# A change to a kernel

A Trainium2 kernel in raw Bass. Each change is traced through the code before it is run; then its result is given, and at the end why.

## The inputs

The reference program's inputs, by name, type and shape:

~~~text
x: float32 [16, 256, 256]
ctx_2048: float32 [16, 256, 512]
mask_BxS2_if0: int32 [16, 256]
mask_BxS2_fk1: float32 [16, 256]
g_xattn: float32 [2]
g_ffn: float32 [2]
L0_xattn_W_in: float32 [256, 256]
L0_xattn_b_in: float32 [256]
L0_xattn_g_res: float32 [256]
L0_xattn_g_init: float32 [512]
L0_ffn_cn_w1: float32 [256, 256]
L0_ffn_cn_b1: float32 [256]
L0_ffn_cn_w2: float32 [256, 128]
L0_ffn_cn_b2: float32 [128]
L0_ffn_cn_w3: float32 [128, 64]
L0_ffn_cn_b3: float32 [64]
L0_ffn_cn_w4: float32 [64, 1]
L0_ffn_cn_b4: float32 [1]
L0_ffn_gc_w1: float32 [256, 128]
L0_ffn_gc_b1: float32 [128]
L0_ffn_gc_w2: float32 [128, 64]
L0_ffn_gc_b2: float32 [64]
L0_ffn_gc_w3: float32 [64, 1]
L0_ffn_gc_b3: float32 [1]
L0_ffn_adaptive_range: float32 [1]
L1_xattn_W_src: float32 [512, 512]
L1_xattn_b_src: float32 [512]
L1_xattn_W_tgt: float32 [256, 256]
L1_xattn_b_tgt: float32 [256]
L1_xattn_W_out: float32 [256, 512]
L1_xattn_b_out: float32 [256]
L1_ffn_U1: float32 [256, 64]
L1_ffn_V1: float32 [64, 1024]
L1_ffn_b1: float32 [1024]
L1_ffn_U2: float32 [1024, 64]
L1_ffn_V2: float32 [64, 256]
L1_ffn_b2: float32 [256]
~~~

## The kernel

This version passes the check below. Parts that the changes do not touch are left out, as marked.

~~~python
import math
from contextlib import ExitStack
import numpy as np
import concourse.bass as bass
from concourse import mybir
F32 = mybir.dt.float32
F32R = mybir.dt.float32r
I32 = mybir.dt.int32
BF16 = mybir.dt.bfloat16
ALU = mybir.AluOpType
ACT = mybir.ActivationFunctionType
P = 128
B, S, D, DC = 16, 256, 256, 512
TILES = B * S // P
TS = S // P
DK = D // P
FK = DC // P
GROUP = 512
GT = GROUP // P
NG = B * S // GROUP
HEADS, HD = 8, 32
QH = 4
# ... lines 23 to 29 stand in the diff
DT = -math.log(-math.expm1(LOGP))
# ... lines 31 to 39 stand in the diff
    eng.wait_ge(sem, count)
def need_alone(eng, sem, count, passed):
    if isinstance(count, int):
        return need(eng, sem, count)
    eng.wait_ge(sem, count)
    eng.sem_inc(passed, 1)
# ... lines 46 to 59 left out
def build(nc, x, ctx_in, lens, mask, g_xattn, g_ffn, w_in, b_in, g_res, g_init,
# ... lines 61 to 66 left out
    with ExitStack() as whole:
        def sb(name, shape, dt=F32, stack=whole):
            return stack.enter_context(nc.sbuf_tensor(name, shape, dt))
        def sem(name):
            return whole.enter_context(nc.semaphore(name))
        bank = [whole.enter_context(nc.psum_tensor(f"bank{i}", [P, 512], F32)) for i in range(8)]
        x_sb = sb("x_sb", [P, TILES, D])
        mu = sb("mu", [P, TILES])
        rstd = sb("rstd", [P, TILES])
        ident = sb("ident", [P, P])
# ... lines 77 to 81 left out
        gates = sb("gates", [P, 4])
# ... lines 83 to 91 left out
        k_gt = sb("k_gt", [P, 1])
        k_one = sb("k_one", [P, 1])
        wsrcT = sb("wsrcT", [P, FK, 2 * D])
        wtgtT = sb("wtgtT", [P, DK, D])
        woutT = sb("woutT", [P, 2 * DK, D])
        bk_col = sb("bk_col", [P, DK])
        bq_col = sb("bq_col", [P, DK])
        u1_sb = sb("u1_sb", [P, DK, 2 * RANK])
        v1_sb = sb("v1_sb", [P, F // P, P])
        b1_col = sb("b1_col", [P, F // P])
        u2_sb = sb("u2_sb", [P, F // P, RANK])
        v2_sb = sb("v2_sb", [P, D])
        n_st = sb("n_st", [P, TS, 6])
# ... lines 105 to 124 stand in the diff
            a_st = [sb(f"a_st{s}", [P, TS, 6], F32, st) for s in range(2)]
            a_mv = [sb(f"a_mv{s}", [P, TS, 2], F32, st) for s in range(2)]
# ... lines 127 to 130 left out
            a_u = [sb(f"a_u{s}", [P, TS, D], F32, st) for s in range(2)]
# ... lines 132 to 158 stand in the diff
            cw4_col = sb("cw4_col", [D // 4, 1], F32, st)
            cw4 = sb("cw4", [D // 4, P], F32, st)
            cb1 = sb("cb1", [P, DK], F32, st)
            cb2 = sb("cb2", [P, 1], F32, st)
            cb3 = sb("cb3", [D // 4, 1], F32, st)
            cb4 = sb("cb4", [P, 1], F32, st)
            gw1 = sb("gw1", [P, DK, D // 2], F32, st)
            gw2 = sb("gw2", [P, D // 4], F32, st)
            gw3_col = sb("gw3_col", [D // 4, 1], F32, st)
            gw3 = sb("gw3", [D // 4, P], F32, st)
# ... lines 169 to 190 stand in the diff
            c_inv = [sb(f"c_inv{h}", [P, TS, QH], F32, st) for h in range(2)]
        with ExitStack() as st:
            d_xn = [sb(f"d_xn{s}", [P, GT, D], F32, st) for s in range(2)]
# ... lines 194 to 203 left out
        s_hit, s_cnt, s_end, s_patch = (sem("hits_ready"), sem("hit_counts_in_psum"), sem("ends_ready"),
                                        sem("patches_ready"))
        s_winT_ps, s_winT = sem("w_inT_in_psum"), sem("w_inT_ready")
        s_wT_ps, s_wT = sem("weightT_in_psum"), sem("weightT_copied")
        s_gate, s_scaled = sem("gates_ready"), sem("weights_scaled")
        s_passed = sem("waits_passed")
# ... lines 210 to 217 left out
        a_nbn, a_nstat, a_npre, a_next = (sem("a_" + n) for n in (
            "next_bn", "next_moments", "next_chain", "next_stats_ready"))
        b_xn_ok, b_xT_ps, b_o_ok = sem("b_xn_ready"), sem("b_xnT_in_psum"), sem("b_state_ready")
        b_ps = [sem(f"b_layer{i}_in_psum") for i in range(1, 5)]
        b_ok = [sem(f"b_layer{i}_ready") for i in range(1, 5)]
        b_gps, b_gok, b_kbok = sem("b_global_in_psum"), sem("b_global_ready"), sem("b_offset_ready")
        b_mid, b_upd = sem("b_update_chain"), sem("b_cycle_done")
        b_back, b_x2 = sem("b_result_in_psum"), sem("b_x_updated")
        b_nbn, b_nstat, b_npre, b_next = (sem("b_" + n) for n in (
            "next_bn", "next_moments", "next_chain", "next_stats_ready"))
        c_ctx_in = [sem(f"c_ctx_in{s}") for s in range(2)]
        c_xn_ok, c_ctxT_ps, c_ctxT_ok, c_xnT_ps, c_xnTq_ok, c_xnT_ok = (sem("c_" + n) for n in (
            "xn_ready", "ctxT_in_psum", "ctxT_copied", "xnT_in_psum", "xnTq_copied", "xnT_copied"))
        c_k_ps, c_k_ok, c_q_ps, c_q_ok, c_v_ps, c_vraw, c_v_ok = (sem("c_" + n) for n in (
            "kT_in_psum", "kT_ready", "qT_in_psum", "qT_ready", "v_in_psum", "v_biased", "v_ready"))
        c_k_split, c_qhi_ok, c_qlo_ok, c_stack_in = (sem("c_" + n) for n in (
            "k_parts_ready", "q_high_ready", "q_low_ready", "stacks_in"))
# ... lines 235 to 289 left out
        WT_BANKS = len(weight_turns) // 4
# ... lines 291 to 296 left out
        def _(sp):
            sp.dma_start(lens_i[:], lens).then_inc(s_lens, 16)
            for dst, src in loads_a:
                sp.dma_start(dst, src, allow_slow_non_contiguous=True).then_inc(s_wa, 16)
            sp.dma_start(a_ctx[0][:], ctx_dram[0]).then_inc(a_ctx_in[0], 16)
            sp.dma_start(a_ctx[1][:], ctx_dram[1]).then_inc(a_ctx_in[1], 16)
            for dst, src in loads_c:
                sp.dma_start(dst, src, allow_slow_non_contiguous=True).then_inc(s_wc, 16)
            for q in range(4):
                sp.dma_start(x_sb[:, q * TILES // 4:(q + 1) * TILES // 4, :].rearrange("p (b k) d -> p b k d", k=TS),
                             x_dram[q * B // 4:(q + 1) * B // 4].rearrange("b p k d -> p b k d")).then_inc(s_x_in, 16)
            for dst, src in loads_d:
                sp.dma_start(dst, src, allow_slow_non_contiguous=True).then_inc(s_wd, 16)
            sp.wait_ge(s_wT, WT_BANKS)
            for dst, src in loads_b:
                sp.dma_start(dst, src, allow_slow_non_contiguous=True).then_inc(s_wb, 16)
            def stream_a(b, s):
                if isinstance(b, int) and b < 2:
                    return
                need(sp, a_u_ok, b - 1)
# ... lines 317 to 327 stand in the diff
                for c, (first, step) in enumerate(((Q_HI, K_HI - Q_HI), (Q_LO, K_HI - Q_LO), (Q_HI, K_LO - Q_HI))):
                    for j in range(QH):
                        sp.dma_start(
# ... lines 331 to 347 left out
        def _(pool):
# ... lines 349 to 361 left out
            def next_stats(b, s, tiles, mv, tmp, nstat, npre, nnext, count):
                need_alone(pool, nstat, count, s_passed)
                nc.gpsimd.tensor_scalar(tmp[:], mv[:, :, 1], LN_EPS, None, ALU.add).then_inc(npre, 1)
                nc.gpsimd.tensor_copy(mu[:, bass.ds(tiles * b, tiles)], mv[:, :, 0]).then_inc(nnext, 1)
                need(pool, npre, count)
                nc.gpsimd.tensor_tensor(rstd[:, bass.ds(tiles * b, tiles)], tmp[:],
                                        neg_half[:, 0:tiles], ALU.pow).then_inc(nnext, 1)
# ... lines 369 to 379 left out
            def bias_a(b):
                need(pool, a_xs_ok, b + 1)
                xb = x_sb[:, bass.ds(TS * b, TS), :]
                nc.gpsimd.tensor_tensor(xb, xb, bin_b[:].unsqueeze(1).to_broadcast([P, TS, D]),
                                        ALU.add).then_inc(a_xb, 1)
# ... lines 385 to 388 left out
            def body_a(b, s):
                if not beyond(b + 2, B):
                    scales_a(b + 2, s)
                if not is_first(b):
                    next_stats(b - 1, 1 - s, TS, n_mv[1 - s], n_tmp[1 - s], a_nstat, a_npre, a_next, b)
                if not is_last(b, B):
# ... lines 395 to 404 stand in the diff
                nc.gpsimd.tensor_tensor(xb, xb, bout_b[:].unsqueeze(1).to_broadcast([P, TS, D]),
                                        ALU.add).then_inc(c_xb, 1)
            def split_k(b):
                need_alone(pool, c_k_ok, b + 1, s_passed)
                need_alone(pool, c_stack_in, 16 * STACK_DMAS * b, s_passed)
                nc.gpsimd.tensor_copy(c_parts[:, K_HI, :, :], c_kT[:]).then_inc(c_k_split, 1)
                need(pool, c_k_split, 2 * b + 1)
                nc.gpsimd.tensor_tensor(c_parts[:, K_LO, :, :], c_kT[:], c_parts[:, K_HI, :, :].bitcast(F32),
                                        ALU.subtract).then_inc(c_k_split, 1)
            def split_q(b):
                need(pool, c_qhi_ok, b + 1)
                nc.gpsimd.tensor_tensor(c_parts[:, Q_LO, :, :], c_qT[:], c_parts[:, Q_HI, :, :].bitcast(F32),
                                        ALU.subtract).then_inc(c_qlo_ok, 1)
            def body_c(b, s):
                if not is_last(b, B):
                    split_k(b + 1)
                    split_q(b + 1)
                    bias_c(b + 1)
# ... lines 423 to 430 stand in the diff
                need(pool, d_xn_ok, n + 1)
                xb = x_sb[:, bass.ds(GT * n, GT), :]
                nc.gpsimd.tensor_tensor(xb, xb, b2_b[:].unsqueeze(1).to_broadcast([P, GT, D]),
                                        ALU.add).then_inc(d_xb, 1)
            over_pairs(pool, NG, bias_d)
        @block.scalar
        def _(act):
# ... lines 438 to 442 left out
            for t in range(WT_BANKS):
                raw, _, f, turned = weight_turns[4 * t]
                act.wait_ge(s_wT_ps, t + 1)
                rows = 512 // turned.shape[2]
# ... lines 447 to 451 left out
            for c in range(DK):
                op = nc.scalar.activation(winT[:, c, :], bank[6][:, c * D:(c + 1) * D], ACT.Copy,
                                          scale=gres_col[:, c:c + 1])
            op.then_inc(s_winT, 1)
            def decays_a(b, s):
                need(act, a_ctx_in[s], 8 * (b - s) + 16)
                need(act, a_scale, b - 1)
                for k in range(TS):
                    op = nc.scalar.activation(a_junk[s][k][:], a_ctx[s][:, k, :], ACT.Square,
                                              accum_out=a_ssq[s][:, k:k + 1])
# ... lines 462 to 465 left out
            def turned_a(b, s):
                need(act, a_xsT_ps, b + 1)
                need(act, a_out_ps, b - 1)
                nc.scalar.copy(a_xsT[s][:].rearrange("p c t -> p (c t)"), bank[s][:]).then_inc(a_xsT_ok, 1)
# ... lines 470 to 476 left out
            turned_a(0, 0)
# ... lines 478 to 541 stand in the diff
                nc.scalar.copy(c_xnT[s][:], c_xnTq[:]).then_inc(c_xnT_ok, 1)
            def exps_c(b, hg, tc):
# ... lines 544 to 546 left out
                for j in range(QH):
                    op = nc.scalar.activation(c_p[hg][:, tc, j, :], c_s[hg][:, tc, j, :], ACT.Exp,
                                              bias=c_nmx[hg][:, tc, j:j + 1], scale=SCALE,
                                              accum_out=c_sum[hg][:, tc, j:j + 1])
# ... lines 551 to 561 left out
            def body_c(b, s):
# ... lines 563 to 577 left out
                if ahead:
                    xnTq_c(b + 2)
# ... lines 580 to 593 stand in the diff
            act.wait_ge(c_nstat, B)
# ... lines 595 to 619 left out
        def _(pe):
# ... lines 621 to 658 left out
            def mix_a(b, s):
# ... lines 660 to 663 left out
                for k in range(TS):
                    dst = bank[2 + s][:, k * D:(k + 1) * D]
# ... lines 666 to 677 left out
            pe.wait_ge(s_wb, 16 * len(loads_b))
# ... lines 679 to 792 stand in the diff
                need(pe, c_stack_in, 16 * STACK_DMAS * (b + 1))
# ... lines 794 to 837 left out
            def body_c(b, s):
# ... lines 839 to 858 left out
                if ahead:
# ... lines 860 to 874 stand in the diff
            update_c(B - 1, 1, 1)
# ... lines 876 to 938 left out
        def _(dve):
# ... lines 940 to 1026 left out
            def finish_a(b, s):
# ... lines 1028 to 1030 left out
                v.scalar_tensor_tensor(xb, bank[2 + s][:], gates[:, 0:1], xb, ALU.mult, ALU.add).then_inc(a_x1, 1)
                next_moments(b, s, a_nbn, a_nstat, a_next, a_x1)
            def body_a(b, s):
# ... lines 1034 to 1036 left out
                    moments_a(b + 2, s)
                if not is_first(b):
# ... lines 1039 to 1050 stand in the diff
            v.tensor_copy(gw3[:], gw3_col[:].to_broadcast([D // 4, P])).then_inc(s_vconst, 1)
            v.tensor_scalar(cb4[:], cb4[:], 0.5, None, ALU.mult).then_inc(s_vconst, 1)
            v.tensor_scalar(gb3[:], gb3[:], 0.5, None, ALU.mult).then_inc(s_vconst, 1)
            v.tensor_scalar(k_tt[:], arange[:], sgn[:], 0.3, ALU.mult, ALU.mult).then_inc(s_vconst, 1)
# ... lines 1055 to 1115 stand in the diff
                for k in range(TS):
                    op = v.tensor_scalar(c_xn[s][:, k, :], x_sb[:, bass.ds(TS * b + k, 1), :].rearrange("p o d -> p (o d)"),
# ... lines 1118 to 1120 left out
            def neg_c(b, s):
                v.tensor_scalar(c_neg[s][:], mask_b[:, bass.ds(b, 1), :].rearrange("p o t -> p (o t)"), 0.0, MASKED,
                                ALU.is_equal, ALU.mult).then_inc(c_neg_ok, 1)
            def biased(dst, src_bank, col, b, ps, ok, used, use_count):
                need(dve, ps, b + 1)
                need(dve, used, use_count)
                for m in range(DK):
                    op = v.scalar_tensor_tensor(dst[:, m, :], src_bank[:, m * S:(m + 1) * S], col[:, m:m + 1],
# ... lines 1129 to 1138 stand in the diff
                    op = v.tensor_scalar(c_v[s][:, k, :], c_v[s][:, k, :],
                                         mask_col[:, bass.ds(b, 1), k], None, ALU.mult)
                op.then_inc(c_v_ok, 1)
# ... lines 1142 to 1177 left out
            def body_c(b, s):
# ... lines 1179 to 1191 left out
                if not last:
                    v_c(b + 1, 1 - s)
                probsT_c(b, 0)
# ... lines 1195 to 1206 stand in the diff
            dve.wait_ge(c_next, 2 * B)
# ... lines 1208 to 1272 left out
~~~

## The check

Each version is built for the chip and then run in the instruction-level simulator with its race detector on. The run must end, and the outputs must be finite and agree with the reference within bounds. A version can fail by a data race, a semaphore race, a deadlock, NaN or inf, wrong values, a read of memory that it has not written, or a refusal by the build. The simulator fills memory that was never written with NaN and refuses most reads of bytes that still belong to an earlier tile.

## Change 1, to the kernel above

~~~diff
--- before.py
+++ after.py
@@ -23,7 +23,9 @@
 F = 1024
 RANK = 64
 CYCLES = 3
-ITEMS = 4 * CYCLES
+LANES = 4
+ROUND = LANES * CYCLES
+ITEMS = NG * CYCLES
 LN_EPS = 1e-5
 RMS_EPS = 1e-5
 LOGP = -0.001
@@ -31,9 +33,22 @@
 SCALE = 1.0 / math.sqrt(HD)
 PARTS = 4
 Q_LO, Q_HI, K_HI, K_LO = range(PARTS)
+GCOL = 8
 V_EARLY = 6
 STACK_DMAS = 3 * QH
 MASKED = -1e30
+def item_at(slot):
+    r, m = divmod(slot, ROUND + 1)
+    return r * ROUND + m if slot >= 0 and m < ROUND and r < NG // LANES else None
+def group_of(m):
+    return m // ROUND * LANES + m % LANES
+def first_slot(n):
+    return n // LANES * (ROUND + 1) + n % LANES
+def globals_at(slot):
+    return [(n, slot - first_slot(n) - 1) for n in range(NG) if 0 <= slot - first_slot(n) - 1 < 3]
+def global_slots_before(slot):
+    return sum(1 for t in range(slot) if globals_at(t))
+SLOTS = first_slot(NG - 1) + ROUND + 1
 def need(eng, sem, count):
     if isinstance(count, int) and count <= 0:
         return
@@ -105,20 +120,6 @@
         n_mv = [sb(f"n_mv{s}", [P, TS, 2]) for s in range(2)]
         n_tmp = [sb(f"n_tmp{s}", [P, TS]) for s in range(2)]
         with ExitStack() as st:
-            lens_i = sb("lens_i", [B, S], I32, st)
-            ones_row = sb("ones_row", [B, S], F32, st)
-            iota_row = sb("iota_row", [P, S], F32, st)
-            winT = sb("winT", [P, DK, D], F32, st)
-            ginit_b = sb("ginit_b", [P, D], F32, st)
-            bin_b = sb("bin_b", [P, D], F32, st)
-            lens_f = sb("lens_f", [B, S], F32, st)
-            bound = sb("bound", [B, S], F32, st)
-            wrap = sb("wrap", [B, S], F32, st)
-            boundT = sb("boundT", [P, TS, B], F32, st)
-            hit = [[sb(f"hit{s}{j}", [P, S], BF16, st) for j in range(TS)] for s in range(2)]
-            bmask = [sb(f"bmask{s}", [P, S], F32, st) for s in range(2)]
-            ones_full = sb("ones_full", [P, S], F32, st)
-            win_raw = sb("win_raw", [P, DK, D], F32, st)
             a_ctx = [sb(f"a_ctx{s}", [P, TS, DC], F32, st) for s in range(2)]
             a_junk = [[sb(f"a_junk{s}{k}", [P, DC], F32, st) for k in range(TS)] for s in range(2)]
             a_ssq = [sb(f"a_ssq{s}", [P, TS], F32, st) for s in range(2)]
@@ -132,27 +133,33 @@
             a_z = [sb(f"a_z{s}", [P, TS, S], F32, st) for s in range(2)]
             a_e = [sb(f"a_e{s}", [P, TS, S], F32, st) for s in range(2)]
             a_mT = [sb(f"a_mT{s}", [P, TS, S], F32, st) for s in range(2)]
+            winT = sb("winT", [P, DK, D], F32, st)
+            ginit_b = sb("ginit_b", [P, D], F32, st)
+            bin_b = sb("bin_b", [P, D], F32, st)
             patches_b = sb("patches_b", [P, B, S], F32, st)
+            ones_row = sb("ones_row", [B, S], F32, st)
+            iota_row = sb("iota_row", [P, S], F32, st)
+            lens_i = sb("lens_i", [B, S], I32, st)
+            lens_f = sb("lens_f", [B, S], F32, st)
+            bound = sb("bound", [B, S], F32, st)
+            wrap = sb("wrap", [B, S], F32, st)
+            boundT = sb("boundT", [P, TS, B], F32, st)
+            hit = [[sb(f"hit{s}{j}", [P, S], BF16, st) for j in range(TS)] for s in range(2)]
+            bmask = [sb(f"bmask{s}", [P, S], F32, st) for s in range(2)]
+            ones_full = sb("ones_full", [P, S], F32, st)
+            win_raw = sb("win_raw", [P, DK, D], F32, st)
             wsrc_raw = sb("wsrc_raw", [P, FK, DC], F32, st)
             wtgt_raw = sb("wtgt_raw", [P, DK, D], F32, st)
             wout_raw = sb("wout_raw", [P, DK, 2 * D], F32, st)
         with ExitStack() as st:
-            b_o = [sb(f"b_o{g}", [P, DK, GROUP], F32, st) for g in range(4)]
-            b_h1 = [sb(f"b_h1{g}", [P, DK, GROUP], F32, st) for g in range(4)]
-            b_h2 = [sb(f"b_h2{g}", [P, GROUP], F32, st) for g in range(4)]
-            b_h3 = [sb(f"b_h3{g}", [D // 4, GROUP], F32, st) for g in range(4)]
-            b_xn = [sb(f"b_xn{g}", [P, GT, D], F32, st) for g in range(4)]
-            b_tt = [sb(f"b_tt{g}", [P, GROUP], F32, st) for g in range(4)]
+            b_o = [sb(f"b_o{g}", [P, DK, GROUP], F32, st) for g in range(LANES)]
+            b_h1 = [sb(f"b_h1{g}", [P, DK, GROUP], F32, st) for g in range(LANES)]
+            b_h2 = [sb(f"b_h2{s}", [P, GROUP], F32, st) for s in range(2)]
+            b_h3 = [sb(f"b_h3{s}", [D // 4, GROUP], F32, st) for s in range(2)]
+            b_tt = [sb(f"b_tt{s}", [P, GROUP], F32, st) for s in range(2)]
             b_t0 = [sb(f"b_t0{s}", [P, GROUP], F32, st) for s in range(2)]
             b_t1 = [sb(f"b_t1{s}", [P, GROUP], F32, st) for s in range(2)]
-            b_sum = sb("b_sum", [P, DK, 8], F32, st)
-            b_g1 = sb("b_g1", [P, 8], F32, st)
-            b_g2 = sb("b_g2", [D // 4, 8], F32, st)
-            b_gt = sb("b_gt", [P, 8], F32, st)
-            b_kb = sb("b_kb", [P, 8], F32, st)
-            b_st = [sb(f"b_st{g}", [P, GT, 6], F32, st) for g in range(4)]
-            b_mv = [sb(f"b_mv{g}", [P, GT, 2], F32, st) for g in range(4)]
-            b_tmp = [sb(f"b_tmp{g}", [P, GT], F32, st) for g in range(4)]
+            b_xn = [sb(f"b_xn{g}", [P, GT, D], F32, st) for g in range(LANES)]
             cw1 = sb("cw1", [P, DK, D], F32, st)
             cw2 = sb("cw2", [P, DK, D // 2], F32, st)
             cw3 = sb("cw3", [P, D // 4], F32, st)
@@ -169,22 +176,31 @@
             gb1 = sb("gb1", [P, 1], F32, st)
             gb2 = sb("gb2", [D // 4, 1], F32, st)
             gb3 = sb("gb3", [P, 1], F32, st)
+            b_sum = sb("b_sum", [P, DK, 2 * LANES], F32, st)
+            b_g1 = sb("b_g1", [P, 2 * LANES], F32, st)
+            b_g2 = sb("b_g2", [D // 4, 2 * LANES], F32, st)
+            b_gt = sb("b_gt", [P, 2 * LANES], F32, st)
+            b_kb = sb("b_kb", [P, 2 * LANES], F32, st)
+            b_st = [sb(f"b_st{g}", [P, GT, 6], F32, st) for g in range(LANES)]
+            b_mv = [sb(f"b_mv{g}", [P, GT, 2], F32, st) for g in range(LANES)]
+            b_tmp = [sb(f"b_tmp{g}", [P, GT], F32, st) for g in range(LANES)]
         with ExitStack() as st:
+            c_s = [sb(f"c_s{h}", [P, TS, QH, S], F32, st) for h in range(2)]
+            c_p = [sb(f"c_p{h}", [P, TS, QH, S], F32, st) for h in range(2)]
+            c_pT = [sb(f"c_pT{h}", [P, QH, TS * S], F32, st) for h in range(2)]
+            c_xnT = [sb(f"c_xnT{s}", [P, DK, S], F32, st) for s in range(2)]
+            c_upT = [sb(f"c_upT{s}", [P, DK, S], F32, st) for s in range(2)]
+            c_neg = [sb(f"c_neg{s}", [P, S], F32, st) for s in range(2)]
+            c_stack = [None, sb("c_stack1", [3 * HD, 2, QH, DK, S], F32R, st)]
+            c_stack[0] = sb("c_stack0", [3 * HD, 2, QH, DK, S], F32R, st)
             c_ctx = [sb(f"c_ctx{s}", [P, TS, DC], F32, st) for s in range(2)]
             c_ctxT = [sb(f"c_ctxT{s}", [P, FK, S], F32, st) for s in range(2)]
             c_xn = [sb(f"c_xn{s}", [P, TS, D], F32, st) for s in range(2)]
-            c_xnT = [sb(f"c_xnT{s}", [P, DK, S], F32, st) for s in range(2)]
             c_xnTq = sb("c_xnTq", [P, DK, S], F32, st)
             c_kT = sb("c_kT", [P, DK, S], F32, st)
             c_qT = sb("c_qT", [P, DK, S], F32, st)
             c_parts = sb("c_parts", [P, PARTS, DK, S], F32R, st)
-            c_stack = [sb(f"c_stack{s}", [3 * HD, 2, QH, DK, S], F32R, st) for s in range(2)]
             c_v = [sb(f"c_v{s}", [P, TS, D], F32, st) for s in range(2)]
-            c_upT = [sb(f"c_upT{s}", [P, DK, S], F32, st) for s in range(2)]
-            c_neg = [sb(f"c_neg{s}", [P, S], F32, st) for s in range(2)]
-            c_s = [sb(f"c_s{h}", [P, TS, QH, S], F32, st) for h in range(2)]
-            c_p = [sb(f"c_p{h}", [P, TS, QH, S], F32, st) for h in range(2)]
-            c_pT = [sb(f"c_pT{h}", [P, QH, TS * S], F32, st) for h in range(2)]
             c_mx = [sb(f"c_mx{h}", [P, TS, QH], F32, st) for h in range(2)]
             c_nmx = [sb(f"c_nmx{h}", [P, TS, QH], F32, st) for h in range(2)]
             c_sum = [sb(f"c_sum{h}", [P, TS, QH], F32, st) for h in range(2)]
@@ -317,11 +333,13 @@
                 need(sp, a_ssqd, b - 1)
                 sp.dma_start(a_ctx[s][:], ctx_dram[b]).then_inc(a_ctx_in[s], 16)
             over_pairs(sp, B, stream_a)
-            need(sp, b_nstat, NG)
+            sp.wait_ge(b_o_ok, 1)
             def stream_c(b, s):
                 need(sp, c_ctxT_ps, 2 * (b - 1))
                 sp.dma_start(c_ctx[s][:], ctx_dram[b]).then_inc(c_ctx_in[s], 16)
             def stack_c(b, s):
+                if isinstance(b, int) and b == 1:
+                    sp.wait_ge(b_nstat, NG)
                 need_alone(sp, c_k_split, 2 * b + 2, s_passed)
                 need_alone(sp, c_qlo_ok, b + 1, s_passed)
                 need_alone(sp, c_s_ps, 2 * (b - 1), s_passed)
@@ -395,10 +413,10 @@
                     bias_a(b + 1)
             over_pairs(pool, B, body_a)
             next_stats(B - 1, 1, TS, n_mv[1], n_tmp[1], a_nstat, a_npre, a_next, B)
-            pool.sem_inc(b_next, 2 * 4)
-            with pool.Fori(0, 2) as half:
-                for g in range(4):
-                    next_stats(4 * half + g, g, GT, b_mv[g], b_tmp[g], b_nstat, b_npre, b_next, 4 * half + g + 1)
+            def stats_b(n):
+                next_stats(n, n % LANES, GT, b_mv[n % LANES], b_tmp[n % LANES], b_nstat, b_npre, b_next, n + 1)
+            for n in range(NG - 2):
+                stats_b(n)
             def bias_c(b):
                 need(pool, c_xn_ok, b + 1)
                 xb = x_sb[:, bass.ds(TS * b, TS), :]
@@ -423,8 +441,10 @@
                 if not is_first(b):
                     next_stats(b - 1, 1 - s, TS, n_mv[1 - s], n_tmp[1 - s], c_nstat, c_npre, c_next, b)
             split_k(0)
+            split_q(0)
             bias_c(0)
-            split_q(0)
+            stats_b(NG - 2)
+            stats_b(NG - 1)
             over_pairs(pool, B, body_c)
             next_stats(B - 1, 1, TS, n_mv[1], n_tmp[1], c_nstat, c_npre, c_next, B)
             def bias_d(n, s):
@@ -478,64 +498,78 @@
             over_pairs(act, B, body_a)
             act.wait_ge(a_out_ps, B)
             act.wait_ge(s_wb, 16 * len(loads_b))
-            def layer_b(layer, half, m):
-                if not 0 <= m < ITEMS:
+            def layer_b(layer, slot):
+                m = item_at(slot)
+                if m is None:
                     return
-                g = m % 4
-                act.wait_ge(b_ps[layer - 1], ITEMS * half + m + 1)
+                g, u = m % LANES, m % 2
+                act.wait_ge(b_ps[layer - 1], m + 1)
                 if layer == 1:
                     for c in range(DK):
                         op = nc.scalar.activation(b_h1[g][:, c, :], bank[2 * g + c][:], ACT.Gelu,
                                                   bias=cb1[:, c:c + 1])
                 elif layer == 2:
-                    op = nc.scalar.activation(b_h2[g][:], bank[2 * g][:], ACT.Gelu, bias=cb2[:])
+                    op = nc.scalar.activation(b_h2[u][:], bank[2 * g][:], ACT.Gelu, bias=cb2[:])
                 elif layer == 3:
-                    op = nc.scalar.activation(b_h3[g][:], bank[2 * g + 1][0:D // 4, :], ACT.Gelu, bias=cb3[:])
+                    op = nc.scalar.activation(b_h3[u][:], bank[2 * g + 1][0:D // 4, :], ACT.Gelu, bias=cb3[:])
                 else:
-                    op = nc.scalar.activation(b_tt[g][:], bank[2 * g][:], ACT.Tanh, bias=cb4[:], scale=0.5)
+                    need(act, b_upd, m - 1)
+                    op = nc.scalar.activation(b_tt[u][:], bank[2 * g][:], ACT.Tanh, bias=cb4[:], scale=0.5)
                 op.then_inc(b_ok[layer - 1], 1)
-            def global_b(step, half):
-                act.wait_ge(b_gps, 3 * half + step + 1)
-                if step == 0:
-                    op = nc.scalar.activation(b_g1[:], bank[1][:, 0:8], ACT.Gelu, bias=gb1[:], scale=1.0 / S)
-                elif step == 1:
-                    op = nc.scalar.activation(b_g2[:], bank[3][0:D // 4, 0:8], ACT.Gelu, bias=gb2[:])
-                else:
-                    op = nc.scalar.activation(b_gt[:], bank[5][:, 0:8], ACT.Tanh, bias=gb3[:], scale=0.5)
+            def turned_b(n):
+                g = n % LANES
+                act.wait_ge(b_xT_ps, n + 1)
+                for c in range(DK):
+                    for q in range(2):
+                        op = nc.scalar.activation(
+                            b_o[g][:, c, q * S:(q + 1) * S], bank[2 * g + c][:, q * S:(q + 1) * S],
+                            ACT.Copy, accum_out=b_sum[:, c, 2 * g + q:2 * g + q + 1])
+                op.then_inc(b_o_ok, 1)
+            def globals_b(slot):
+                work = globals_at(slot)
+                if not work:
+                    return
+                src = bank[2 * (item_at(slot - 1) % LANES) + 1]
+                act.wait_ge(b_gps, global_slots_before(slot) + 1)
+                for n, layer in work:
+                    two = slice(2 * (n % LANES), 2 * (n % LANES) + 2)
+                    ps = slice(GCOL * layer, GCOL * layer + 2)
+                    if layer == 0:
+                        op = nc.scalar.activation(b_g1[:, two], src[:, ps], ACT.Gelu, bias=gb1[:], scale=1.0 / S)
+                    elif layer == 1:
+                        op = nc.scalar.activation(b_g2[:, two], src[0:D // 4, ps], ACT.Gelu, bias=gb2[:])
+                    else:
+                        op = nc.scalar.activation(b_gt[:, two], src[:, ps], ACT.Tanh, bias=gb3[:], scale=0.5)
                 op.then_inc(b_gok, 1)
             act.wait_ge(s_vconst, 8)
-            with act.Fori(0, 2) as half:
-                for g in range(4):
-                    act.wait_ge(b_xT_ps, 4 * half + g + 1)
-                    for c in range(DK):
-                        for q in range(2):
-                            op = nc.scalar.activation(
-                                b_o[g][:, c, q * S:(q + 1) * S], bank[2 * g + c][:, q * S:(q + 1) * S],
-                                ACT.Copy, accum_out=b_sum[:, c, 2 * g + q:2 * g + q + 1])
-                    op.then_inc(b_o_ok, 1)
-                for m in range(ITEMS + 3):
-                    layer_b(4, half, m - 3)
-                    layer_b(3, half, m - 2)
-                    if 1 <= m <= 3:
-                        global_b(m - 1, half)
-                    layer_b(2, half, m - 1)
-                    layer_b(1, half, m)
-            act.wait_ge(b_nstat, NG)
+            for n in range(LANES):
+                turned_b(n)
+            def slot_b(slot):
+                layer_b(4, slot - 3)
+                layer_b(3, slot - 2)
+                for n in range(LANES, NG):
+                    if slot == first_slot(n):
+                        turned_b(n)
+                layer_b(2, slot - 1)
+                globals_b(slot)
+                layer_b(1, slot)
+            for slot in range(SLOTS - 2):
+                slot_b(slot)
             act.wait_ge(s_wc, 16 * len(loads_c))
-            def ctxT_c(b, s, h):
+            def ctxT_c(b, s, h, src=4):
                 need(act, c_ctxT_ps, 2 * b + 2 - h)
                 need(act, c_v_ps, b - 1)
                 nc.scalar.copy(c_ctxT[s][:, 2 * h:2 * h + 2, :].rearrange("p c t -> p (c t)"),
-                               bank[4 + h][:]).then_inc(c_ctxT_ok, 1)
+                               bank[src + h][:]).then_inc(c_ctxT_ok, 1)
             def high_q(b):
                 need(act, c_q_ok, b + 1)
                 need(act, c_stack_in, 16 * STACK_DMAS * b)
                 nc.scalar.copy(c_parts[:, Q_HI, :, :], c_qT[:]).then_inc(c_qhi_ok, 1)
-            def xnTq_c(b):
+            def xnTq_c(b, src=5):
                 need(act, c_xnT_ps, b + 1)
                 need(act, c_q_ps, b)
                 need(act, c_xnT_ok, b)
-                nc.scalar.copy(c_xnTq[:].rearrange("p c t -> p (c t)"), bank[5][:]).then_inc(c_xnTq_ok, 1)
+                nc.scalar.copy(c_xnTq[:].rearrange("p c t -> p (c t)"), bank[src][:]).then_inc(c_xnTq_ok, 1)
             def xnT_c(b, s):
                 need(act, c_xnTq_ok, b + 1)
                 need(act, c_out_ps, b - 1)
@@ -580,14 +614,16 @@
                     ctxT_c(b + 2, s, 0)
                 update_c(b, s, 0)
                 exps_c(b, 1, 1)
-            ctxT_c(0, 0, 1)
-            ctxT_c(0, 0, 0)
-            xnTq_c(0)
+            ctxT_c(0, 0, 1, 0)
+            ctxT_c(0, 0, 0, 0)
+            xnTq_c(0, 2)
+            slot_b(SLOTS - 2)
+            high_q(0)
+            ctxT_c(1, 1, 1, 2)
+            act.wait_ge(b_nstat, NG)
             xnT_c(0, 0)
-            high_q(0)
-            ctxT_c(1, 1, 1)
-            xnTq_c(1)
-            ctxT_c(1, 1, 0)
+            ctxT_c(1, 1, 0, 3)
+            xnTq_c(1, 0)
             over_pairs(act, B, body_c)
             probsT_c(B - 1, 1)
             update_c(B - 1, 1, 1)
@@ -679,114 +715,122 @@
             pe.wait_ge(s_vconst, 8)
             pe.wait_ge(s_wT, WT_BANKS)
             pe.wait_ge(a_x1, B)
-            def layer_b(layer, half, m):
-                if not 0 <= m < ITEMS:
+            def layer_b(layer, slot):
+                m = item_at(slot)
+                if m is None:
                     return
-                g, n = m % 4, ITEMS * half + m
+                g, u = m % LANES, m % 2
                 lo, hi = bank[2 * g], bank[2 * g + 1]
                 if layer == 1:
-                    if m < 4:
-                        pe.wait_ge(b_o_ok, 4 * half + g + 1)
+                    if m % ROUND < LANES:
+                        pe.wait_ge(b_o_ok, group_of(m) + 1)
                     else:
-                        pe.wait_ge(b_upd, n - 3)
+                        pe.wait_ge(b_upd, m - LANES + 1)
                     for h in range(DK):
                         for c in range(DK):
                             op = mm((lo, hi)[h][:], cw1[:, c, h * P:(h + 1) * P], b_o[g][:, c, :],
                                     start=c == 0, stop=c == DK - 1)
                 elif layer == 2:
-                    pe.wait_ge(b_ok[0], n + 1)
+                    pe.wait_ge(b_ok[0], m + 1)
                     for c in range(DK):
                         op = mm(lo[:], cw2[:, c, :], b_h1[g][:, c, :], start=c == 0, stop=c == DK - 1)
                 elif layer == 3:
-                    pe.wait_ge(b_ok[1], n + 1)
-                    op = mm(hi[0:D // 4, :], cw3[:], b_h2[g][:], start=True, stop=True)
+                    pe.wait_ge(b_ok[1], m + 1)
+                    need(pe, b_gok, global_slots_before(slot + 2))
+                    op = mm(hi[0:D // 4, :], cw3[:], b_h2[u][:], start=True, stop=True)
                 else:
-                    pe.wait_ge(b_ok[2], n + 1)
-                    op = mm(lo[:], cw4[:], b_h3[g][:], start=True, stop=True)
+                    pe.wait_ge(b_ok[2], m + 1)
+                    op = mm(lo[:], cw4[:], b_h3[u][:], start=True, stop=True)
                 op.then_inc(b_ps[layer - 1], 1)
-            def global_b(step, half):
-                if step == 0:
-                    pe.wait_ge(b_o_ok, 4 * half + 4)
-                    pe.wait_ge(b_ok[0], ITEMS * half + 1)
-                    for c in range(DK):
-                        op = mm(bank[1][:, 0:8], gw1[:, c, :], b_sum[:, c, :], start=c == 0, stop=c == DK - 1)
-                elif step == 1:
-                    pe.wait_ge(b_ok[0], ITEMS * half + 2)
-                    pe.wait_ge(b_gok, 3 * half + 1)
-                    op = mm(bank[3][0:D // 4, 0:8], gw2[:], b_g1[:], start=True, stop=True)
-                else:
-                    pe.wait_ge(b_ok[0], ITEMS * half + 3)
-                    pe.wait_ge(b_gok, 3 * half + 2)
-                    op = mm(bank[5][:, 0:8], gw3[:], b_g2[:], start=True, stop=True)
+            def globals_b(slot):
+                work = globals_at(slot)
+                if not work:
+                    return
+                dst = bank[2 * (item_at(slot - 1) % LANES) + 1]
+                need(pe, b_gok, global_slots_before(slot))
+                for n, layer in work:
+                    two = slice(2 * (n % LANES), 2 * (n % LANES) + 2)
+                    ps = slice(GCOL * layer, GCOL * layer + 2)
+                    if layer == 0:
+                        for c in range(DK):
+                            op = mm(dst[:, ps], gw1[:, c, :], b_sum[:, c, two], start=c == 0, stop=c == DK - 1)
+                    elif layer == 1:
+                        op = mm(dst[0:D // 4, ps], gw2[:], b_g1[:, two], start=True, stop=True)
+                    else:
+                        op = mm(dst[:, ps], gw3[:], b_g2[:, two], start=True, stop=True)
                 op.then_inc(b_gps, 1)
-            def back_b(half, g):
-                pe.wait_ge(b_upd, ITEMS * half + ITEMS - 4 + g + 1)
+            def turn_b(n):
+                g = n % LANES
+                pe.wait_ge(b_xn_ok, n + 1)
+                need(pe, b_x2, n - LANES + 1)
+                for c in range(DK):
+                    for k in range(GT):
+                        op = nc.tensor.transpose(bank[2 * g + c][:, k * P:(k + 1) * P],
+                                                 b_xn[g][:, k, c * P:(c + 1) * P], ident[:])
+                op.then_inc(b_xT_ps, 1)
+            def back_b(n):
+                g = n % LANES
+                pe.wait_ge(b_upd, n // LANES * ROUND + ROUND - LANES + g + 1)
                 for k in range(GT):
                     for c in range(DK):
                         op = nc.tensor.transpose(
                             bank[2 * g + k // 2][:, (k % 2) * D + c * P:(k % 2) * D + (c + 1) * P],
                             b_o[g][:, c, k * P:(k + 1) * P], ident[:])
                 op.then_inc(b_back, 1)
-            with pe.Fori(0, 2) as half:
-                for g in range(4):
-                    pe.wait_ge(b_xn_ok, 4 * half + g + 1)
-                    pe.wait_ge(b_x2, 4 * half + g + 1)
-                    for c in range(DK):
-                        for k in range(GT):
-                            op = nc.tensor.transpose(bank[2 * g + c][:, k * P:(k + 1) * P],
-                                                     b_xn[g][:, k, c * P:(c + 1) * P], ident[:])
-                    op.then_inc(b_xT_ps, 1)
-                for m in range(ITEMS + 3):
-                    layer_b(4, half, m - 3)
-                    if 2 <= m <= 4:
-                        pe.wait_ge(b_gok, 3 * half + m - 1)
-                    layer_b(3, half, m - 2)
-                    layer_b(2, half, m - 1)
-                    if 1 <= m <= 3:
-                        global_b(m - 1, half)
-                    layer_b(1, half, m)
-                    if m >= ITEMS:
-                        back_b(half, m - ITEMS)
-                back_b(half, 3)
-            pe.wait_ge(b_x2, NG + 4)
-            def ctxT_c(b, s, h):
+            def slot_b(slot):
+                layer_b(4, slot - 3)
+                for n in range(LANES, NG):
+                    if slot == first_slot(n):
+                        turn_b(n)
+                layer_b(3, slot - 2)
+                for n in range(NG):
+                    if slot == first_slot(n) + ROUND:
+                        back_b(n)
+                layer_b(2, slot - 1)
+                globals_b(slot)
+                layer_b(1, slot)
+            for n in range(LANES):
+                turn_b(n)
+            for slot in range(SLOTS - 2):
+                slot_b(slot)
+            def ctxT_c(b, s, h, dst=4):
                 need(pe, c_ctx_in[s], 8 * (b - s) + 16)
                 need(pe, (c_vraw, c_q_ok)[h], b)
                 for c in range(2):
                     for k in range(TS):
                         f = 2 * h + c
-                        op = nc.tensor.transpose(bank[4 + h][:, c * S + k * P:c * S + (k + 1) * P],
+                        op = nc.tensor.transpose(bank[dst + h][:, c * S + k * P:c * S + (k + 1) * P],
                                                  c_ctx[s][:, k, f * P:(f + 1) * P], ident[:])
                 op.then_inc(c_ctxT_ps, 1)
-            def k_c(b, s):
+            def k_c(b, s, dst=4):
                 need(pe, c_ctxT_ok, 2 * b + 2)
                 for m in range(DK):
                     for f in range(FK):
-                        op = mm(bank[4][:, m * S:(m + 1) * S], wsrcT[:, f, m * P:(m + 1) * P],
+                        op = mm(bank[dst][:, m * S:(m + 1) * S], wsrcT[:, f, m * P:(m + 1) * P],
                                 c_ctxT[s][:, f, :], start=f == 0, stop=f == FK - 1)
                 op.then_inc(c_k_ps, 1)
-            def xnT_c(b, s):
+            def xnT_c(b, s, dst=5):
                 need(pe, c_xn_ok, b + 1)
                 need(pe, c_ctxT_ok, 2 * b + 1)
                 for c in range(DK):
                     for k in range(TS):
-                        op = nc.tensor.transpose(bank[5][:, c * S + k * P:c * S + (k + 1) * P],
+                        op = nc.tensor.transpose(bank[dst][:, c * S + k * P:c * S + (k + 1) * P],
                                                  c_xn[s][:, k, c * P:(c + 1) * P], ident[:])
                 op.then_inc(c_xnT_ps, 1)
-            def v_c(b, s, first_part, last_part):
+            def v_c(b, s, first_part, last_part, dst=4):
                 if first_part == 0:
                     need(pe, c_k_ok, b + 1)
                 for part in range(first_part, last_part):
                     k, f = divmod(part, FK)
-                    op = mm(bank[4][:, k * D:(k + 1) * D], c_ctxT[s][:, f, k * P:(k + 1) * P],
+                    op = mm(bank[dst][:, k * D:(k + 1) * D], c_ctxT[s][:, f, k * P:(k + 1) * P],
                             wsrcT[:, f, D:2 * D], start=f == 0, stop=f == FK - 1)
                 if last_part == TS * FK:
                     op.then_inc(c_v_ps, 1)
-            def q_c(b, s):
+            def q_c(b, s, dst=5):
                 need(pe, c_xnTq_ok, b + 1)
                 for m in range(DK):
                     for c in range(DK):
-                        op = mm(bank[5][:, m * S:(m + 1) * S], wtgtT[:, c, m * P:(m + 1) * P],
+                        op = mm(bank[dst][:, m * S:(m + 1) * S], wtgtT[:, c, m * P:(m + 1) * P],
                                 c_xnTq[:, c, :], start=c == 0, stop=c == DK - 1)
                 op.then_inc(c_q_ps, 1)
             def scores_c(b, s, hg):
@@ -860,15 +904,26 @@
                     xnT_c(b + 2, s)
                     ctxT_c(b + 2, s, 0)
                 update_c(b, s, 0)
-            ctxT_c(0, 0, 1)
-            ctxT_c(0, 0, 0)
-            k_c(0, 0)
-            xnT_c(0, 0)
-            v_c(0, 0, 0, TS * FK)
-            q_c(0, 0)
-            ctxT_c(1, 1, 1)
-            xnT_c(1, 1)
-            ctxT_c(1, 1, 0)
+            pe.wait_ge(b_x2, LANES + 1)
+            ctxT_c(0, 0, 1, 0)
+            ctxT_c(0, 0, 0, 0)
+            pe.wait_ge(b_x2, LANES + 2)
+            xnT_c(0, 0, 2)
+            slot_b(SLOTS - 2)
+            k_c(0, 0, 3)
+            q_c(0, 0, 0)
+            slot_b(SLOTS - 1)
+            pe.wait_ge(c_ctxT_ok, 2)
+            for part in range(TS * FK):
+                k, f = divmod(part, FK)
+                op = mm(bank[1][:, k * D:(k + 1) * D], c_ctxT[0][:, f, k * P:(k + 1) * P],
+                        wsrcT[:, f, D:2 * D], start=f == 0, stop=f == FK - 1)
+            op.then_inc(c_v_ps, 1)
+            ctxT_c(1, 1, 1, 2)
+            ctxT_c(1, 1, 0, 3)
+            xnT_c(1, 1, 0)
+            pe.wait_ge(b_x2, NG)
+            pe.wait_ge(c_xnTq_ok, 2)
             over_pairs(pe, B, body_c)
             probsT_c(B - 1, 1)
             out_begin(B - 1, 1)
@@ -1039,12 +1094,25 @@
                     finish_a(b - 1, 1 - s)
                 if not is_last(b, B):
                     operands_a(b + 1, 1 - s)
+            def rows(t, count):
+                return x_sb[:, bass.ds(t, count), :].rearrange("p k d -> p (k d)")
+            def xn_b(n):
+                need(dve, b_xT_ps, n - LANES + 1)
+                for k in range(GT):
+                    t = GT * n + k
+                    op = v.tensor_scalar(b_xn[n % LANES][:, k, :], rows(t, 1), mu[:, t:t + 1], rstd[:, t:t + 1],
+                                         ALU.subtract, ALU.mult)
+                op.then_inc(b_xn_ok, 1)
             dve.wait_ge(s_x_in, 16 * 4)
             moments_a(0, 0)
             moments_a(1, 1)
             normalise_a(0, 0)
             operands_a(0, 0)
             over_pairs(dve, B, body_a)
+            dve.wait_ge(s_wT, WT_BANKS)
+            dve.wait_ge(a_next, 2 * LANES * GT // TS)
+            for n in range(LANES):
+                xn_b(n)
             finish_a(B - 1, 1)
             dve.wait_ge(s_wb, 16 * len(loads_b))
             v.tensor_copy(cw4[:], cw4_col[:].to_broadcast([D // 4, P])).then_inc(s_vconst, 1)
@@ -1055,61 +1123,60 @@
             v.tensor_scalar(k_gt[:], arange[:], sgn[:], 0.7, ALU.mult, ALU.mult)
             v.tensor_scalar(k_one[:], sgn[:], 0.1, None, ALU.mult).then_inc(s_vconst, 1)
             dve.wait_ge(s_vconst, 8)
-            dve.wait_ge(s_wT, WT_BANKS)
             dve.wait_ge(a_next, 2 * B)
-            dve.sem_inc(b_x2, 4)
-            def cycle_b(half, m):
-                g, n = m % 4, ITEMS * half + m
-                dve.wait_ge(b_ok[3], n + 1)
+            def cycle_b(slot):
+                m = item_at(slot)
+                if m is None:
+                    return
+                g, u, n = m % LANES, m % 2, group_of(m)
+                if m % ROUND < LANES:
+                    two = slice(2 * g, 2 * g + 2)
+                    dve.wait_ge(b_gok, global_slots_before(first_slot(n) + 3) + 1)
+                    v.tensor_scalar(b_kb[:, two], b_gt[:, two], k_gt[:], k_one[:], ALU.mult, ALU.add)\
+                        .then_inc(b_kbok, 1)
+                    dve.wait_ge(b_kbok, n + 1)
+                dve.wait_ge(b_ok[3], m + 1)
                 for q in range(2):
-                    tq = b_tt[g][:, q * S:(q + 1) * S]
+                    tq = b_tt[u][:, q * S:(q + 1) * S]
                     op = v.tensor_scalar(tq, tq, k_tt[:], b_kb[:, 2 * g + q:2 * g + q + 1], ALU.mult, ALU.add)
                 op.then_inc(b_mid, 1)
-                dve.wait_ge(b_mid, 2 * n + 1)
-                v.tensor_tensor(b_t0[m % 2][:], b_tt[g][:], b_o[g][:, 1, :], ALU.mult)
-                v.tensor_tensor(b_t1[m % 2][:], b_tt[g][:], b_o[g][:, 0, :], ALU.mult).then_inc(b_mid, 1)
-                dve.wait_ge(b_mid, 2 * n + 2)
-                v.tensor_tensor(b_o[g][:, 0, :], b_o[g][:, 0, :], b_t0[m % 2][:], ALU.add)
-                v.tensor_tensor(b_o[g][:, 1, :], b_o[g][:, 1, :], b_t1[m % 2][:], ALU.subtract).then_inc(b_upd, 1)
-            def rows(t, count):
-                return x_sb[:, bass.ds(t, count), :].rearrange("p k d -> p (k d)")
-            def x_b(half, g):
-                n = 4 * half + g
+                dve.wait_ge(b_mid, 2 * m + 1)
+                v.tensor_tensor(b_t0[u][:], b_tt[u][:], b_o[g][:, 1, :], ALU.mult)
+                v.tensor_tensor(b_t1[u][:], b_tt[u][:], b_o[g][:, 0, :], ALU.mult).then_inc(b_mid, 1)
+                dve.wait_ge(b_mid, 2 * m + 2)
+                v.tensor_tensor(b_o[g][:, 0, :], b_o[g][:, 0, :], b_t0[u][:], ALU.add)
+                v.tensor_tensor(b_o[g][:, 1, :], b_o[g][:, 1, :], b_t1[u][:], ALU.subtract).then_inc(b_upd, 1)
+            def x_b(n):
                 dve.wait_ge(b_back, n + 1)
                 for h in range(2):
                     xh = rows(GT * n + 2 * h, 2)
-                    op = v.scalar_tensor_tensor(xh, bank[2 * g + h][:], gates[:, 1:2], xh, ALU.mult, ALU.add)
+                    op = v.scalar_tensor_tensor(xh, bank[2 * (n % LANES) + h][:], gates[:, 1:2], xh,
+                                                ALU.mult, ALU.add)
                 op.then_inc(b_x2, 1)
-            with dve.Fori(0, 2) as half:
-                for g in range(4):
-                    for k in range(GT):
-                        t = GT * (4 * half + g) + k
-                        op = v.tensor_scalar(b_xn[g][:, k, :], rows(t, 1), mu[:, bass.ds(t, 1)],
-                                             rstd[:, bass.ds(t, 1)], ALU.subtract, ALU.mult)
-                    op.then_inc(b_xn_ok, 1)
-                dve.wait_ge(b_gok, 3 * half + 3)
-                v.tensor_scalar(b_kb[:], b_gt[:], k_gt[:], k_one[:], ALU.mult, ALU.add).then_inc(b_kbok, 1)
-                dve.wait_ge(b_kbok, half + 1)
-                for m in range(ITEMS):
-                    cycle_b(half, m)
-                    if m >= ITEMS - 2:
-                        x_b(half, m - ITEMS + 2)
-                x_b(half, 2)
-                x_b(half, 3)
-                for g in range(4):
-                    n = 4 * half + g
-                    need_alone(dve, b_x2, 4 + n + 1, s_passed)
-                    for k in range(GT):
-                        op = v.bn_stats(b_st[g][:, k, :], rows(GT * n + k, 1))
-                    op.then_inc(b_nbn, 1)
-                for g in range(4):
-                    n = 4 * half + g
-                    need_alone(dve, b_nbn, n + 1, s_passed)
-                    need_alone(dve, b_next, 2 * (n + 1), s_passed)
-                    for k in range(GT):
-                        op = v.bn_aggr(b_mv[g][:, k, :], b_st[g][:, k, :])
-                    op.then_inc(b_nstat, 1)
-            dve.wait_ge(b_next, 2 * NG + 2 * 4)
+            def stats_b(n):
+                g = n % LANES
+                dve.wait_ge(b_x2, n + 1)
+                need(dve, b_nstat, n - LANES + 1)
+                for k in range(GT):
+                    op = v.bn_stats(b_st[g][:, k, :], rows(GT * n + k, 1))
+                op.then_inc(b_nbn, 1)
+                dve.wait_ge(b_nbn, n + 1)
+                need(dve, b_next, 2 * (n - LANES + 1))
+                for k in range(GT):
+                    op = v.bn_aggr(b_mv[g][:, k, :], b_st[g][:, k, :])
+                op.then_inc(b_nstat, 1)
+            def slot_b(slot):
+                for n in range(NG):
+                    if slot == first_slot(n) + ROUND:
+                        x_b(n)
+                cycle_b(slot - 3)
+                for n in range(NG):
+                    if slot == first_slot(n) + ROUND:
+                        stats_b(n)
+                    if n >= LANES and slot == n + 1:
+                        xn_b(n)
+            for slot in range(3, SLOTS - 2):
+                slot_b(slot)
             dve.wait_ge(s_wc, 16 * len(loads_c))
             def xn_c(b, s):
                 need(dve, c_xnT_ps, b - 1)
@@ -1129,10 +1196,10 @@
                                                 mask_b[:, bass.ds(b, 1), :].rearrange("p o t -> p (o t)"),
                                                 ALU.add, ALU.mult)
                 op.then_inc(ok, 1)
-            def v_c(b, s):
+            def v_c(b, s, src=4):
                 need(dve, c_v_ps, b + 1)
                 need(dve, c_up_ps, 2 * (b - 1))
-                v.tensor_tensor(c_v[s][:], bank[4][:].rearrange("p (k d) -> p k d", k=TS),
+                v.tensor_tensor(c_v[s][:], bank[src][:].rearrange("p (k d) -> p k d", k=TS),
                                 bv_b[:].unsqueeze(1).to_broadcast([P, TS, D]), ALU.add).then_inc(c_vraw, 1)
                 need(dve, c_vraw, b + 1)
                 for k in range(TS):
@@ -1195,12 +1262,15 @@
                 if not first:
                     finish_c(b - 1, 1 - s)
                 normalise_c(b, 1)
+            dve.wait_ge(b_next, 2)
             xn_c(0, 0)
             xn_c(1, 1)
+            slot_b(SLOTS - 2)
+            biased(c_kT, bank[3], bk_col, 0, c_k_ps, c_k_ok, c_k_split, 0)
+            biased(c_qT, bank[0], bq_col, 0, c_q_ps, c_q_ok, c_qlo_ok, 0)
+            slot_b(SLOTS - 1)
+            v_c(0, 0, 1)
             neg_c(0, 0)
-            biased(c_kT, bank[4], bk_col, 0, c_k_ps, c_k_ok, c_k_split, 0)
-            v_c(0, 0)
-            biased(c_qT, bank[5], bq_col, 0, c_q_ps, c_q_ok, c_qlo_ok, 0)
             over_pairs(dve, B, body_c)
             probsT_c(B - 1, 1)
             finish_c(B - 1, 1)
~~~

### Trace

1. The diff, in order.
 - Constants: `item_at`, `group_of`, `first_slot`, `globals_at` and `SLOTS` replace `half`/`m`.
 - Phase A: setup buffers move behind the `a_*` buffers.
 - Phase B: `b_h2`, `b_h3`, `b_tt` shrink to two slots; `b_xn` moves later; small tiles go last.
 - Phase C: reordered, with `c_stack1` before `c_stack0`.
 - SP: waits `b_o_ok` 1 early; `b_nstat` NG is waited only at `stack_c(1)`.
 - Pool: drops the `b_next` preload of 8; runs `stats_b(6)` and `stats_b(7)` after `split_q(0)` and `bias_c(0)`.
 - ACT and PE: unrolled slots; C's prologue uses banks 0 to 3.
 - DVE: early `xn_b`, unrolled slots, C's prologue mixed with the last two slots.

2. Slot numbers. NG = 8, LANES = 4, ROUND = 12. `first_slot` gives 0..3 and 13..16; `SLOTS` = 16 + 12 + 1 = 29. `item_at` gives items 0..11 on slots 0..11, None on 12, 12..23 on 13..24, None after. `globals_at` is nonempty on slots 1..6 and 14..19, so `item_at(slot - 1)` is never None there.

3. Are two slots enough for `b_tt`, `b_h2`, `b_h3`? ACT layer 4 waits `b_upd` for m - 1, so item m-2 is finished. ACT layer 2 of m waits PE's layer 2 of m (slot m+1), which PE issues after layer 3 of m-2 (slot m). Layer 3 of m (slot m+2) follows layer 4 of m-2 (slot m+1). The Trainium skill's TensorE page says that matmuls complete in program order, so both hold.

4. Globals. Slot 3 writes columns 16:18 for n=0, 8:10 for n=1 and 0:2 for n=2 in bank 5. Each group ends before the next starts, so a cleared written bit harms nothing. Layer 3 of an item waits `global_slots_before(slot + 2)`: item 2 at slot 4 waits 3, covering slots 1..3. `b_sum` is covered because PE's layer 1 at `first_slot(n)` waited `b_o_ok` n+1. DVE waits `global_slots_before(first_slot(n) + 3) + 1`, which is 3 for n=0, the slot producing `b_gt`.

5. Does the round change deadlock? At slot 12 `back_b(0)` waits `b_upd` 9, made by DVE at slot 11. At 13 `turn_b(4)` waits `b_x2` 1 from DVE slot 12. At 15 `back_b(3)` waits 12, made at DVE slot 14; at 16 `turn_b(7)` waits `b_x2` 4, made at slot 15. No cycle. The removed preloads of `b_x2` and `b_next` are matched by counts without the offset: `b_x2` n-3, `b_next` 2(n-3).

6. Early `xn_b`. `a_next` >= 2·4·4/2 = 16 covers 8 batches, hence tiles 0..15, groups 0..3. `b_xn` lies at 53248..69632 from the region base. Its old tenants include `patches_b` and setup data. Some sizes and readers there are in left-out lines, so that part stays open.

7. C layout against B, in bytes per partition from the common base. B: `b_o` 16384, `b_h1` 32768, `b_h2` 36864, `b_h3` 40960, `b_tt` 45056, `b_t0` 49152, `b_t1` 53248, `b_xn` 69632, `cw1` 71680, `cw2` 72704, `cw3` 72960, `cw4_col`+`cw4` 73476, the `cb` tiles 73496, `gw1` 74520, `gw2` 74776, `gw3_col`+`gw3` 75292, the `gb` tiles 75304, `b_sum` 75368, `b_g1`..`b_kb` 75496, `b_st` 75880, `b_mv` 76008, `b_tmp` 76072.
 C: `c_s` 16384, `c_p` 32768, `c_pT` 49152, `c_xnT` 53248, `c_upT` 57344, `c_neg` 59392, `c_stack1` 75776, then `c_stack0` from 75776. If both regions are stacked from one base without padding, the first 296 bytes of `c_stack0` cover `b_st[3]`, `b_mv` and `b_tmp`; padding only pushes B further.

8. Is `stack_c(0)` ordered after their use? It waits `c_k_split` 2 and `c_qlo_ok` 1, while `sp.wait_ge(b_nstat, NG)` applies only for `b == 1`. Pool issues `stats_b(NG - 2)` and `stats_b(NG - 1)` after `split_q(0)`, and these use `b_mv` and `b_tmp`. DVE's `slot_b(SLOTS - 1)` writes `b_st[3]` after the biased copies. Nothing orders the DMA against those. The destination line is left out, but the special case for b = 1 indicates `c_stack[s]`. This is a race as far as that holds.

9. PSUM banks of the C prologue on PE. `ctxT_c(0, 0, 1, 0)` uses bank 1, and h=0 uses bank 0, both after `b_x2` 5. `xnT_c(0, 0, 2)` uses bank 2 after `b_x2` 6. `k_c` uses bank 3, `q_c` bank 0 after `c_xnTq_ok` 1 (ACT's bank 0 copy precedes it), and V uses bank 1 after `c_ctxT_ok` 2. These are clean.

10. Batch 1. The code is `ctxT_c(1, 1, 1, 2)` then `ctxT_c(1, 1, 0, 3)`, writing `bank[dst + h]`: 2 + 1 = 3, then 3 + 0 = 3. Both halves go to bank 3. What holds the second write back until ACT has copied the first? Its waits are `c_ctx_in[1]` >= 16 and `need(pe, (c_vraw, c_q_ok)[h], b)` with h = 0, so `c_vraw` >= 1. That comes from DVE's `v_c(0, 0, 1)`, which waits `c_v_ps` 1, and PE raised that before either batch 1 transpose. No ACT event of batch 1 is in it.
 ACT copies bank 3 in `ctxT_c(1, 1, 1, 2)` after `c_ctxT_ps` 3 and then raises `c_ctxT_ok` to 3. PE's first wait for `c_ctxT_ok` 3 is in `xnT_c(1, 1, 0)`, issued after the second half. The replaced code put the halves in banks 5 and 4, so it needed no such wait. `c_vraw` can already be 1 when the first half ends; PE then writes bank 3 while ACT reads it.

11. Could the DVE or ACT chain order it indirectly? `c_q_ok` 1 gates only the first half and is raised before ACT's copy. `c_v_ok`, `c_vraw` and `b_x2` do not depend on that copy. No printed line closes it. The PSUM page of the Trainium skill says that a TensorE write and a ScalarE read on one bank and quadrant at once raise a collision.

12. Weighing. The bank 3 overlap is unordered on every schedule, from printed lines alone. The `c_stack0` overlap is a second race of the same kind. The slot counts are consistent, so neither a deadlock nor a semaphore race is expected first. Wrong halves of the turned context could follow, but the detector should report the unordered access before outputs are compared. The forecast is a data race.

Verdict before the run: it fails with a data race (chance of passing: 4 in 100).

### Result

The version failed with a data race.

~~~text
RaceCondition: Single-core race (core 0)
WRITE(cw1) without proper synchronization with prior op READ(bmask0) which is DVE instruction #57, but this WRITE is only synchronized with DVE instructions through #56. The current op is SDMA packets on HWDGE queue of SP (qSPDynamicHW) engines 0,1,2,3,4,5,6,7,8,9,10,11,12,13,14,15 (#31 on engine 0).
Prior Instruction I-3869 : DVE TensorScalarPtr wait:S[ends_ready]>=15 out=[dt.float32@patches_b_set+3584:[[4096, 128], [1, 256]]] in=[dt.float32@ones_full_set:[[256, 128], [1, 256]], 0, dt.float32@bmask0_set:[[256, 128], [1, 256]]] op0=AluOpType.mult reverse0=False op1=AluOpType.add reverse1=False apply_transpose=False is_tensor_scalar_addr=False is_scalar_tensor_tensor=True is_tensor_tensor_scan=True negate_second_output=False  update:S[patches_ready]++1
Current Instruction I-84 :  SP DMACopy wait:S[weightT_copied]>=7 out=[dt.float32@cw1_set:[[512, 128], [256, 2], [1, 256]]] in=[dt.float32@in_L0_ffn_cn_w1_set:[[256, 128], [32768, 2], [1, 256]]] queue=qSPDynamicHW mode=Copy oob_is_err=True cce_op=AluOpType.bypass single_packet=False ant_dge_precooked=True  update:S[weights_b_in]+=16
~~~

## Trying a fix

DVE instruction #57 is the batch 14 scan (3584 = 14 * 256): it reads `bmask0`. The SP load of `cw1` waits only for `weightT_copied` >= 7 and is ordered through DVE #56. Moving the setup tiles behind `a_*`, together with `b_h2`, `b_h3` and `b_tt` shrunk to two slots, put `bmask0` under `cw1`; the old `s_wT` wait suited a load over raw weights. By step 7's sizes, `ones_full` and `win_raw` likely lie under the other loads. SP must wait for all B scans (`s_patch`, one increment each, likely) and for `s_winT`, which likely follows PE's reads of `win_raw`. Waiting there keeps the layout. The same slip is at `stack_c(0)`, step 8, which needs `b_nstat` and, for Pool, `b_next`. Step 10's bank 3 clash is also mended: half 0 takes bank 2, free after `c_xnTq_ok` 1.

~~~diff
--- before.py
+++ after.py
@@ -325,4 +325,6 @@
                 sp.dma_start(dst, src, allow_slow_non_contiguous=True).then_inc(s_wd, 16)
             sp.wait_ge(s_wT, WT_BANKS)
+            sp.wait_ge(s_winT, 1)
+            sp.wait_ge(s_patch, B)
             for dst, src in loads_b:
                 sp.dma_start(dst, src, allow_slow_non_contiguous=True).then_inc(s_wb, 16)
@@ -339,6 +341,7 @@
                 sp.dma_start(c_ctx[s][:], ctx_dram[b]).then_inc(c_ctx_in[s], 16)
             def stack_c(b, s):
-                if isinstance(b, int) and b == 1:
+                if isinstance(b, int) and b == 0:
                     sp.wait_ge(b_nstat, NG)
+                    sp.wait_ge(b_next, 2 * NG)
                 need_alone(sp, c_k_split, 2 * b + 2, s_passed)
                 need_alone(sp, c_qlo_ok, b + 1, s_passed)
@@ -623,5 +626,5 @@
             act.wait_ge(b_nstat, NG)
             xnT_c(0, 0)
-            ctxT_c(1, 1, 0, 3)
+            ctxT_c(1, 1, 0, 2)
             xnTq_c(1, 0)
             over_pairs(act, B, body_c)
@@ -921,5 +924,5 @@
             op.then_inc(c_v_ps, 1)
             ctxT_c(1, 1, 1, 2)
-            ctxT_c(1, 1, 0, 3)
+            ctxT_c(1, 1, 0, 2)
             xnT_c(1, 1, 0)
             pe.wait_ge(b_x2, NG)
~~~

The loads now follow every scan and the `winT` copies, and both come before batch 2 of `stream_a` is needed, so no cycle is expected. `b_nstat` 8 and `b_next` 16 do not depend on any stack. Bank 2 serves half 0 on both engines. The risks are a different total on `patches_ready`, and another overlap in left-out lines, chiefly early `xn_b` over `patches_b`, hidden so far by the first report. Chance of passing: 66 in 100.

The patched version passed the check.

The pass confirms that the reported pair is closed and that nothing else is reported; the version was not run on a chip. The patch cures the fault, but no run tested its four hunks apart. It adds some order: `c_stack[0]` loses its early start, and `b_nstat` is already implied by `b_next` 16, as Pool's `stats_b(7)` waits for it. The `s_patch` total and the readers of `win_raw` were guessed from left-out lines.

## Why change 1 failed

The rule that decides is the one that the message applies: a DMA's write must be ordered after every earlier use of its bytes, and a wait on another chain of work covers a read only where that chain is itself ordered after the read. Here `weightT_copied` >= 7 carried order only through DVE #56.

Counted without padding, in the passing kernel `bmask0` began 12416 bytes into the phase region, under `b_o`, while `cw1` began at 82688. The layout protected the pair, not the wait.

A chip is exposed too: by the Trainium skill's overview, unsynchronised access to one memory is a real hazard. The DMA could replace mask bytes mid-scan. Whether timing makes it bite is not run.

The trace in hindsight. The outcome was reached by a wrong cause: steps 8 and 10 name other pairs, and step 12 expects the detector to report an overlap of that kind.

Step 6 came nearest but looked only at `b_xn` and left its tenants open. Step 7 computed `cw1` at 69632..71680 yet set it only against phase C. SP's wait before `loads_b` was never tested.

Both named overlaps stand up in the printed lines, step 8 with a left-out DMA destination; neither was reported. The patched version orders the first, by the waits in `stack_c(0)`, and removes the second, as the h=0 half uses bank 2.

To carry over. When buffers are reordered in regions that successive phases share, set the bytes of each first write, above all an early DMA's, against the previous phase's new layout, and check that the write is ordered after the last use, on every engine, of every old tenant there.
